# A change to a kernel

A Trainium2 kernel in raw Bass. Each change is traced through the code before it is run; then its result is given, and at the end why.

## The inputs

The reference program's inputs, by name, type and shape:

~~~text
x: float32 [8, 128, 512]
ctx_4096: float32 [8, 128, 512]
g_xattn: float32 [2]
g_ffn: float32 [2]
L0_xattn_Wq: float32 [512, 4096]
L0_xattn_Wk: float32 [512, 1024]
L0_xattn_Wv: float32 [512, 1024]
L0_xattn_Wo: float32 [4096, 512]
L0_xattn_q_norm_w: float32 [128]
L0_xattn_k_norm_w: float32 [128]
L0_ffn_w_gate: float32 [1376, 512]
L0_ffn_w_up: float32 [1376, 512]
L0_ffn_w_down: float32 [512, 1376]
L1_ffn_router_w: float32 [512, 16]
L1_ffn_router_b: float32 [16]
L1_ffn_router_bias: float32 [16]
L1_ffn_ew1: float32 [16, 512, 128]
L1_ffn_eb1: float32 [16, 128]
L1_ffn_ew2: float32 [16, 512, 128]
L1_ffn_eb2: float32 [16, 128]
L1_ffn_ew3: float32 [16, 128, 512]
L1_ffn_eb3: float32 [16, 512]
L1_ffn_sw1: float32 [512, 256]
L1_ffn_sb1: float32 [256]
L1_ffn_sw2: float32 [512, 256]
L1_ffn_sb2: float32 [256]
L1_ffn_sw3: float32 [256, 512]
L1_ffn_sb3: float32 [512]
~~~

## The kernel

This version passes the check below. Parts that the changes do not touch are left out, as marked.

~~~python
from contextlib import ExitStack
import concourse.bass as bass
from concourse import mybir
F32 = mybir.dt.float32
F32R = mybir.dt.float32r
ALU = mybir.AluOpType
ACT = mybir.ActivationFunctionType
AX = mybir.AxisListType
BF16 = mybir.dt.bfloat16
I32 = mybir.dt.int32
I8 = mybir.dt.int8
U32 = mybir.dt.uint32
P = 128
D = 512
KC = D // P
NB = 8
G = 8
R = 4
PAIRS = NB // 2
# ... lines 20 to 27 left out
E = 16
EG = 4
TOP = 2
SHARED = 2
BLOCKS = NB * TOP
TILES = BLOCKS + E - 1
TL = 32
# ... lines 35 to 37 left out
CTX_SCALE = float(P) ** -0.5
# ... lines 39 to 44 stand in the diff
        def sb(name, shape, dt=F32):
            return top.enter_context(nc.sbuf_tensor(name, shape, dt))
        def sem(name):
            return top.enter_context(nc.semaphore(name))
        x_sb = sb("x_sb", [P, NB, D])
        ident = sb("ident", [P, P])
# ... lines 51 to 55 left out
        ln_mv = [sb(f"ln_mv{i}", [P, NB, 2]) for i in range(2)]
# ... lines 57 to 59 left out
        router_wr = sb("router_wr", [P, KC, E])
        router_wh = sb("router_wh", [P, KC, E], F32R)
# ... lines 62 to 67 left out
        pos_row = sb("pos_row", [P, P])
# ... lines 69 to 76 left out
        sel = sb("sel", [P, P])
        sel_t = sb("sel_t", [P, TL + 2], F32R)
# ... lines 79 to 81 left out
        place_id = sb("place_id", [P, TOP * NB])
        start = nc.sbuf_base
        at = [start]
        def put(name, shape, dt=F32):
            size = 4
            for n in shape[1:]:
                size *= n
            t = nc.alloc_sbuf_tensor_at(name, shape, dt, offset=at[0])
            at[0] += -(-size // 32) * 32
            return t
# ... lines 92 to 117 left out
        here = at[0]
        ctx_raw = put("ctx_raw", [P, KC, NB * P])
        at[0] = here
# ... lines 121 to 124 left out
        at[0] = start
# ... lines 126 to 139 left out
        tr_end, at[0] = at[0], tr_at
        twice = put("twice", [P, 2, 2 * D], I32)
        whole = put("whole", [P, 2, 2 * D], I8)
        at[0] = tr_end
        stage_at = at[0]
        at[0] = stage_at - NB * P * 4
        gate_t = put("gate_t", [P, NB * P], F32R)
        at[0] = gu_at
        s_raw = put("s_raw", [P, SHARED, EW])
        at[0] = gu_at - 2 * EW * 4
        weights_at = at[0]
        y_back = put("y_back", [P, NB, TOP * D])
        at[0] = stage_at
# ... lines 153 to 168 stand in the diff
        at[0] += 2 * D * 4 + 2 * D * 4
        bias_t = put("bias_t", [P, EW // 2], F32R)
        inner_at = at[0]
        expert_0_at = inner_at + SHARED * 2 * D * 4
        at[0] = start
        x_cols = put("x_cols", [P, BLOCKS * D])
        at[0] = start + 8 * D * 4
        s_rows = put("s_rows", [P, 4, D])
        moved = [(expert_0_at - weights_at) // 4, (expert_1_at - weights_at) // 4]
        at[0] = weights_at
        weights = put("weights", [P, max(moved) + EW])
        at[0] = inner_at
        iq = put("iq", [P, CH, NB * P], F32R)
        silu_gate = put("silu_gate", [P, 2, D])
        at[0] = inner_at
        at[0] = gu_at + SHARED * EW * 4
        e12_hi = put("e12_hi", [P, 2, 2 * KC, P], F32R)
        e12_lo = put("e12_lo", [P, 2, 2 * KC, P], F32R)
        at[0] = inner_at + 2 * SHARED * 2 * D * 4
# ... lines 188 to 190 left out
        e_h = put("e_h", [P, 2, D])
        h_hi = put("h_hi", [P, SHARED, 2, D], F32R)
        h_lo = put("h_lo", [P, SHARED, 2, D], F32R)
        logits_t = put("logits_t", [E, 2, 4 * P])
        here = at[0]
        at[0] = inner_at
        block_w = put("block_w", [P, 2, 2 * D])
        at[0] = inner_at + 2 * SHARED * 2 * D * 4
        y_rows = put("y_rows", [P, 2, D])
        at[0] = e_h_at + 2 * D * 4
        diagonal = put("diagonal", [P, len(PE_TILES) * TOP, P])
        at[0] = here
        r_score, r_masked, r_work, r_rest, r_both, slot = (
            put(n, [P, NB, E]) for n in ("r_score", "r_masked", "r_work", "r_rest", "r_both", "slot"))
        here = at[0]
# ... lines 206 to 223 stand in the diff
        g_silu = put("g_silu", [P, 2, P])
        g_ht = put("g_ht", [P, 2, P])
        bank = [top.enter_context(nc.psum_tensor(f"bank{i}", [P, 512], F32)) for i in range(8)]
        ln_rows = [first_rows, moe_rows]
# ... lines 228 to 235 left out
        x_loaded = [sem(f"x_loaded{i}") for i in range(PAIRS)]
# ... lines 237 to 240 left out
        ctx_loaded = [sem(f"ctx_loaded{i}") for i in range(PAIRS)]
# ... lines 242 to 247 left out
        ln_transposed = [sem(f"ln_transposed{i}") for i in range(2)]
        ln_hi_ready = [sem(f"ln_hi_ready{i}") for i in range(2)]
        ln_lo_ready = [sem(f"ln_lo_ready{i}") for i in range(2)]
# ... lines 251 to 272 left out
        s_loaded = sem("s_loaded")
# ... lines 274 to 282 stand in the diff
        x_rows_turned, x_cols_ready = sem("x_rows_turned"), sem("x_cols_ready")
        g_done, g_silu_ready, g_ht_ready = sem("g_done"), sem("g_silu_ready"), sem("g_ht_ready")
        block_w_ready = sem("block_w_ready")
# ... lines 286 to 292 stand in the diff
        wd_hi_ready = sem("wd_hi_ready")
# ... lines 294 to 306 left out
        context_done = sem("context_done")
# ... lines 308 to 315 stand in the diff
        e_lo_ready = sem("e_lo_ready")
# ... lines 317 to 319 left out
        h_hi_ready = sem("h_hi_ready")
        h_lo_ready = sem("h_lo_ready")
# ... lines 322 to 334 stand in the diff
            return eng.matmul(out_ap, a_hi, b_hi, start=False, stop=stop)
        def ln_bank(s, i):
            if s == 0 and NB // 2 <= i < NB:
                return bank[i - 2]
            return bank[6 + i % 2] if s == 0 and NB <= i < 2 * NB else bank[2 * s + i % 2]
        shared_order = ((0, 0), (1, 0), (0, 1), (1, 1))
# ... lines 341 to 366 left out
        def _(sp):
# ... lines 368 to 373 left out
            def load_group(g):
                first = isinstance(g, int)
# ... lines 376 to 436 left out
            def load_weights(first, last):
                for e in range(first, last):
                    at_w = moved[e] if e < 2 else e * EW
                    sp.dma_start(weights[:, at_w:at_w + EW], r_w[e, :, :]).then_inc(weights_loaded, 16)
# ... lines 441 to 449 left out
            load_weights(0, 1)
            load_weights(7, 14)
            sp.wait_ge(x2_ready, 2 * NB)
# ... lines 453 to 469 stand in the diff
            sp.wait_ge(stored, 16 * NB)
        @block.gpsimd
        def _(pool):
            pool.memset(ident[:, :], 0.0).then_inc(consts_ready, 1)
# ... lines 474 to 479 left out
            def routing_maps():
# ... lines 481 to 490 left out
                pool.memset(first_step[:, E:E + 1], float(TL)).then_inc(maps_ready, 1)
# ... lines 492 to 494 left out
                pool.memset(sel[:, :], 0.0).then_inc(maps_ready, 1)
# ... lines 496 to 571 left out
            def gu_low(c, j, width):
                pool.wait_ge(gu_hi_ready, c + 1)
                pool.tensor_tensor(gu_lo[:, j, :, :, 0:width].rearrange("p a c n -> p (a c) n"),
                                   gu_raw[:, j, :, :, 0:width].rearrange("p a c n -> p (a c) n"),
                                   gu_hi[:, j, :, :, 0:width].bitcast(F32).rearrange("p a c n -> p (a c) n"),
                                   ALU.subtract).then_inc(gu_lo_ready, 1)
            def wd_low(c, j, width):
                pool.wait_ge(wd_hi_ready, c + 1)
                dst = bass.ds(c, 1)
                pool.tensor_tensor(wd_lo[0:width, dst, :].rearrange("p a n -> p (a n)"), wd_raw[0:width, j, :],
                                   wd_hi[0:width, dst, :].rearrange("p a n -> p (a n)").bitcast(F32),
                                   ALU.subtract).then_inc(wd_lo_ready, 1)
# ... lines 584 to 591 left out
            for t in range(3, NB):
# ... lines 593 to 601 stand in the diff
                                   e12_hi[:, e, :, :].bitcast(F32).rearrange("p c n -> p (c n)"),
                                   ALU.subtract).then_inc(e_lo_ready, 1)
            def outer_low(e):
                pool.wait_ge(e_hi_ready, SHARED + e + 1)
                pool.tensor_tensor(e3_lo[:, e, :], s_raw[:, e, 2 * D:EW], e3_hi[:, e, :].bitcast(F32),
                                   ALU.subtract).then_inc(e_lo_ready, 1)
# ... lines 608 to 615 left out
            def hidden_low(n):
                pool.wait_ge(h_hi_ready, n + 1)
                e, half = shared_order[n]
                pool.tensor_tensor(h_lo[:, e, half, :], e_h[:, n % 2, :], h_hi[:, e, half, :].bitcast(F32),
                                   ALU.subtract).then_inc(h_lo_ready, 1)
# ... lines 621 to 623 left out
            pool.wait_ge(ln_transposed[0], 3 * NB)
            pool.memset(first_rows[:, :, :], 0.0).then_inc(gate_step, 1)
# ... lines 626 to 632 stand in the diff
            pool.wait_ge(gate_step, 4)
# ... lines 634 to 643 stand in the diff
                    .then_inc(x_rows_loaded[j % 4], 16)
            def scatter(j):
                pool.wait_ge(y_rows_ready, j + 1)
                pool.indirect_dma_start(y_dram[:, :], bass.IndirectOffsetOnAxis(ap=place_i[:, j:j + 1], axis=0),
                                        y_rows[:, j % 2, :], None, bounds_check=TOP * NB * P - 1, oob_is_err=False)\
                    .then_inc(y_stored[j % 2], 16)
            for j in range(4):
                gather(j)
            pool.wait_ge(tokens_ready, 2)
# ... lines 653 to 658 left out
        def _(act):
            def ln_high(i, dst, s=0):
                act.wait_ge(ln_transposed[s], i + 1)
                act.activation(dst, ln_bank(s, i)[:, :].rearrange("p (c n) -> p c n", c=KC), ACT.Copy)\
                   .then_inc(ln_hi_ready[s], 1)
            def wkv_high(g):
                act.wait_ge(wkv_loaded, g * 16 + 16)
                act.wait_ge(kv_done, g * (2 * PAIRS))
                act.activation(wkv_hi[:, :, :], wkv_raw[:, :, :], ACT.Copy).then_inc(wkv_hi_ready, 1)
            def wq_high(g):
                act.wait_ge(wq_loaded, g * 16 + 16)
                act.wait_ge(q_done, g * (2 * PAIRS))
                for h in range(R):
                    cols = slice(h * HD, h * HD + HD)
                    act.activation(wq_hi[:, :, cols], wq_raw[:, :, cols], ACT.Copy).then_inc(wq_hi_ready, 1)
            def wo_high(g):
                act.wait_ge(wo_loaded, g * 16 + 16)
                act.wait_ge(y_done, g * NB)
                for h in range(R):
                    act.activation(wo_hi[:, h, :], wo_raw[:, h, :], ACT.Copy).then_inc(wo_hi_ready, 1)
# ... lines 679 to 826 left out
            def outer_high(e):
                act.activation(e3_hi[:, e, :], s_raw[:, e, 2 * D:EW], ACT.Copy).then_inc(e_hi_ready, 1)
            def silu_of(n):
                e, half = shared_order[n]
                act.wait_ge(h_done, 2 * n + 1)
                if n >= 2:
                    act.wait_ge(h_lo_ready, n - 1)
                act.activation(e_h[:, n % 2, :], inner_bank(n, 0)[:, :], ACT.Silu, bias=b12[:, e, 0:1]).then_inc(silu_ready, 1)
            def hidden_high(n):
                e, half = shared_order[n]
                act.wait_ge(h_ready, n + 1)
                act.activation(h_hi[:, e, half, :], e_h[:, n % 2, :], ACT.Copy).then_inc(h_hi_ready, 1)
            def shared_rows(t):
                act.wait_ge(e_done, t + 1)
# ... lines 841 to 847 stand in the diff
# ... lines 848 to 859 left out
            def copy_logits(half):
                act.wait_ge(router_done, half + 1)
                act.activation(logits_t[:, half, :], route_bank[half][0:E, :], ACT.Copy).then_inc(logits_copied, 1)
            for s in range(NB + 3):
# ... lines 864 to 869 left out
# ... lines 870 to 876 stand in the diff
                        act.wait_ge(context_done, s - 1)
                    act.activation(sim[:, :], bank[6][:, 0:P], ACT.Exp, bias=sim_bias[:, :], scale=CTX_SCALE,
                                   accum_out=sim_sum[:, :]).then_inc(sim_exp, 1)
# ... lines 880 to 895 left out
            act.activation(gate_rows_of[:, :, 0:2, 0:E].bitcast(F32R),
                           gate_rows_of[:, :, 2, 0:E].unsqueeze(2).broadcast_to([P, NB, 2, E]), ACT.Copy)\
               .then_inc(gate_step, 1)
            hidden_high(2)
# ... lines 900 to 907 stand in the diff
# ... lines 908 to 910 left out
# ... lines 911 to 917 stand in the diff
# ... lines 918 to 924 left out
            def take_y(j):
                act.wait_ge(r_done, j + 1)
                if j >= 2:
                    act.wait_ge(y_stored[j % 2], 16 * (j // 2))
                act.activation(y_rows[:, j % 2, :], bank[6 + j % 2][:, :], ACT.Copy).then_inc(y_rows_ready, 1)
# ... lines 930 to 932 left out
            for j in range(TILES):
                if j + 1 < TILES:
                    routed_silu(j + 1)
# ... lines 936 to 941 stand in the diff
                act.wait_ge(sum_copied, n + 1)
                act.dma_start(out[t, :, :], x_sb[:, t, :]).then_inc(stored, 16)
        @block.vector
        def _(dve):
            def ln_stats_of(i, t, s=0):
                dve.bn_stats(ln_stats[s][:, i % NB, :], x_sb[:, t, :]).then_inc(ln_stat[s], 1)
                dve.wait_ge(ln_stat[s], 3 * i + 1)
                dve.bn_aggr(ln_mv[s][:, i % NB, :], ln_stats[s][:, i % NB, :]).then_inc(ln_stat[s], 1)
                dve.wait_ge(ln_stat[s], 3 * i + 2)
                dve.tensor_scalar(ln_var[s][:, i % NB, :], ln_mv[s][:, i % NB, 1:2], LN_EPS, None, ALU.add)\
# ... lines 952 to 962 stand in the diff
                dve.tensor_tensor(lo, ln_bank(s, i)[:, :].rearrange("p (c n) -> p c n", c=KC), hi.bitcast(F32),
                                  ALU.subtract).then_inc(ln_lo_ready[s], 1)
# ... lines 965 to 970 left out
            def k_norm(pair):
# ... lines 972 to 974 left out
                for i in range(4):
                    dve.tensor_tensor_reduce(k_junk[:, i, :], k_rows[:, i, :], k_rows[:, i, :], 1.0 / HD, 0.0, ALU.mult,
                                             ALU.add, k_ss[:, i:i + 1]).then_inc(k_ss_ready, 1)
                dve.wait_ge(k_ss_ready, pair * 4 + 4)
                dve.tensor_scalar(k_var[:, :], k_ss[:, :], RMS_EPS, None, ALU.add).then_inc(k_var_ready, 1)
# ... lines 980 to 1202 left out
            def step(ins):
                steps[0] += 1
                ins.then_inc(router_step, 1)
                dve.wait_ge(router_step, steps[0])
# ... lines 1207 to 1282 left out
            def router_choice():
                step(dve.tensor_scalar(r_low[:, :, :], r_above[:, :, :], EG_KEPT - 0.5, LOW, ALU.is_gt, ALU.mult))
                step(dve.tensor_tensor(by_group(r_masked), by_group(r_score), spread(r_low[:, :, :], E // EG), ALU.add))
                first_of_largest(r_masked[:, :, :], E, r_work[:, :, :], r_pick[:, 0, :, :], pick_order[:, 0:NB])
                step(dve.scalar_tensor_tensor(out=r_rest[:, :, :], in0=r_pick[:, 0, :, :], scalar=LOW,
# ... lines 1288 to 1299 stand in the diff
                                              in1=pos_row[:, 0:E], op0=ALU.min, op1=ALU.add))
                step(dve.tensor_scalar(sel_from[:, :], first_step[:, 0:E], token_id[:, 0:1], None, ALU.is_le))
                for col in (0, 32):
                    dve.scalar_tensor_tensor(out=sel[:, col:col + E], in0=first_step[:, 1:E + 1], scalar=token_id[:, 0:1],
                                             in1=sel_from[:, :], op0=ALU.is_gt, op1=ALU.mult).then_inc(sel_step, 1)
            def places():
                step(dve.tensor_tensor(slot[:, :, :], start_slot[:, :].unsqueeze(1).broadcast_to([P, NB, E]),
                                       bank[6][:, 0:NB * E].rearrange("p (t e) -> p t e", e=E), ALU.add))
                step(dve.tensor_tensor(r_mult[:, :, :, :], r_pick[:, :, :, :],
                                       slot[:, :, :].unsqueeze(1).broadcast_to([P, TOP, NB, E]), ALU.mult))
                step(dve.tensor_reduce(dest[:, :].rearrange("p (c t) -> p c t", c=TOP), r_mult[:, :, :, :], AX.X, ALU.add))
                step(dve.tensor_scalar(dest_block[:, :], dest[:, :], 0.5 - P / 2, 1.0 / P, ALU.add, ALU.mult))
# ... lines 1312 to 1348 stand in the diff
                step(dve.tensor_tensor(r_mult[:, :, :, :], r_pick[:, :, :, :],
                                       gates[:, :, :].unsqueeze(1).broadcast_to([P, TOP, NB, E]), ALU.mult))
                step(dve.tensor_reduce(slot_gates[:, :].rearrange("p (c t) -> p c t", c=TOP), r_mult[:, :, :, :], AX.X,
                                       ALU.add))
            def hidden(n):
                e, half = shared_order[n]
                dve.wait_ge(silu_ready, n + 1)
# ... lines 1356 to 1365 stand in the diff
            def routed_hidden(j):
# ... lines 1367 to 1369 left out
                dve.scalar_tensor_tensor(out=g_ht[:, j % 2, :], in0=bank[j % 2][:, P:2 * P], scalar=block_b[:, 1, j:j + 1],
                                         in1=g_silu[:, j % 2, :], op0=ALU.add, op1=ALU.mult).then_inc(g_ht_ready, 1)
            def take_weights(j):
# ... lines 1373 to 1378 left out
                at_w = dve.value_load(offset_i[0:1, j:j + 1], min_val=0, max_val=max(moved))
                dve.tensor_copy(block_w[:, j % 2, :], weights[:, bass.ds(at_w, 2 * D)]).then_inc(block_w_ready, 1)
            def take_biases():
                dve.wait_ge(tokens_done, 2)
                dve.wait_ge(h_lo_ready, 3)
                dve.tensor_copy(block_b[:, :, :].rearrange("p c n -> p (c n)"), bank[6][:, P:P + 2 * TL])\
                    .then_inc(offset_ready, 1)
            def gate_diagonals():
                dve.wait_ge(e_done, NB)
                for t in PE_TILES:
                    for c in range(TOP):
                        col = c * NB + t
                        dve.tensor_scalar(diagonal[:, PE_TILES.index(t) * TOP + c, :], ident[:, :],
# ... lines 1392 to 1399 stand in the diff
            take_logits(0)
# ... lines 1401 to 1403 left out
            router_groups()
# ... lines 1405 to 1419 stand in the diff
                routed_hidden(j)
                if j + 2 < TILES:
# ... lines 1422 to 1431 left out
        def _(pe):
            pe.wait_ge(consts_ready, 6)
# ... lines 1434 to 1440 stand in the diff
                half = i // 2
# ... lines 1442 to 1465 left out
            def kv_half(g, p, half):
                pair = g * PAIRS + p
                first = isinstance(pair, int) and pair == 0 and half == 0
                if half == 0:
                    if p == 0:
                        pe.wait_ge(wkv_lo_ready, 1 if first else 2 * g + 2)
# ... lines 1472 to 1664 left out
            def context(t):
# ... lines 1666 to 1669 left out
                pe.matmul(bank[7][:, :], sim[:, :], ctx_rows[:, t % 2, :], start=True, stop=True)\
# ... lines 1671 to 1677 stand in the diff
                    pe.wait_ge(silu_ready, 1)
# ... lines 1679 to 1689 left out
            def inner_part(n, i, chunks=range(KC)):
                e, half = shared_order[n]
                if i == 0 and 0 in chunks:
                    pe.wait_ge(e_lo_ready, e + 1)
                    if n >= 2:
                        pe.wait_ge(h_ready, n - 1)
                tok = slice(half * D, half * D + D)
                for k in chunks:
                    mm = three(pe, inner_bank(n, i)[:, :], e12_hi[:, e, i * KC + k, :], e12_lo[:, e, i * KC + k, :],
                               xt_hi[:, k, tok], xt_lo[:, k, tok], k == 0, k == KC - 1)
                if KC - 1 in chunks:
                    mm.then_inc(h_done, 1)
            def outer(t):
                half, tok = t // 4, slice(t % 4 * P, t % 4 * P + P)
                if t % 4 == 0:
                    pe.wait_ge(e_lo_ready, 2 * SHARED)
                    pe.wait_ge(h_lo_ready, 2 * half + 2)
# ... lines 1707 to 1713 stand in the diff
                if t < 2:
                    pe.wait_ge(gate_step, 8)
                pe.matmul(bank[4 + t % 2][:, :], gate_t[:, t * P:t * P + P], bias_t[:, 2 * P:EW // 2],
                          start=False, stop=True).then_inc(e_done, 1)
            def turn_gates():
# ... lines 1719 to 1721 left out
                for t in range(NB):
# ... lines 1723 to 1729 stand in the diff
                for back in range(1, NB + 1):
# ... lines 1731 to 1749 stand in the diff
                pe.matmul(bank[6][0:1, 0:TL], expert_at[0:E, :], sel_t[0:E, 0:TL].bitcast(F32), start=True,
                          stop=True)
                pe.matmul(bank[6][0:1, TL:2 * TL], block_at[0:E, 0:1], sel_t[0:E, 0:TL].bitcast(F32), start=True,
# ... lines 1753 to 1758 stand in the diff
                    pe.wait_ge(x_cols_ready, j - 1)
                else:
                    pe.wait_ge(h_ready, 2 * SHARED)
                for c in range(KC):
                    mm = pe.transpose(bank[2 + j % 2][:, c * P:c * P + P], x_rows[:, j % 4, c * P:c * P + P], ident[:, :])
                mm.then_inc(x_rows_turned, 1)
            def routed_inner(j):
                if j < BLOCKS:
# ... lines 1767 to 1791 left out
            for s in range(NB + 2):
# ... lines 1793 to 1810 left out
                if s == NB - 1:
                    pe.wait_ge(down_cut, 4 * (NB - 1) + 2)
                    inner_part(0, 0, range(0, 2))
                if s == NB:
# ... lines 1815 to 1838 stand in the diff
            pe.wait_ge(logits_ready, 2)
# ... lines 1840 to 1853 stand in the diff
            def load_offset(j):
                at_weights.append(pe.value_load(offset_i[0:1, j:j + 1], min_val=0, max_val=max(moved)))
                at_cols.append(pe.value_load(offset_i[0:1, TL + j:TL + j + 1], min_val=0, max_val=min(j, BLOCKS - 1) * D))
# ... lines 1857 to 1862 left out
            for j in range(TILES):
# ... lines 1864 to 1868 left out
                if j + 4 < TILES:
# ... lines 1870 to 1879 stand in the diff
                mm.then_inc(summed, 1)
def kernel(**inputs):
# ... lines 1882 to 1924 left out
    rows_dram = nc.dram_tensor("rows_dram", (NB * P, D), F32, kind="Internal").ap()
    y_dram = nc.dram_tensor("y_dram", (TOP * NB * P, D), F32, kind="Internal").ap()
    build(nc, rows_dram=rows_dram, y_dram=y_dram, out=out, **args)
    r = run_bass_kernel_spmd(nc, [arrays], core_ids=[0])
    return r.results[0]["out"]
~~~

## The check

Each version is built for the chip and then run in the instruction-level simulator with its race detector on. The run must end, and the outputs must be finite and agree with the reference within bounds. A version can fail by a data race, a semaphore race, a deadlock, NaN or inf, wrong values, a read of memory that it has not written, or a refusal by the build. The simulator fills memory that was never written with NaN and refuses most reads of bytes that still belong to an earlier tile. The race detector takes semaphore waits and drains, with what follows from them, as order. Queue order serves between TensorE's matmuls and transposes, except in the row-tile case below; on another engine it does not order a compute instruction's write after an earlier compute instruction's read, whatever the distance. It also counts as data races, when nothing orders them, two engines on one PSUM bank and 32-partition quadrant, reads included; two matmuls from different row tiles of one tiling mode into one bank and quadrant; and two Pool instructions in which different Q7 cores both read or both write the same 16 partitions, the cores being counted from each operand's start partition. A wait on an engine's compute instruction covers its earlier compute instructions. Most reads of SBUF or PSUM bytes last written under another tensor's name are refused, padding included.

## Change 1, to the kernel above

~~~diff
--- before.py
+++ after.py
@@ -39,6 +39,7 @@
 LOW = -3.0e38
 EG_KEPT = 2
 PE_TILES = (2, 5)
+LOADS = ((0, 1), (1, 1), (2, 2), (4, 2), (6, 1), (7, 1))
 def build(nc, x, ctx, ctx_t, g_xattn, g_ffn, wq, wkv, wo, q_w, k_w, w_gate, w_up, w_down, router_w, router_b,
           router_bias, s_w, s_b12, r_w, e_b, rows_dram, y_dram, out):
     with ExitStack() as top:
@@ -153,16 +154,12 @@
         ctx_rows = put("ctx_rows", [P, 2, D])
         ctx_cols = put("ctx_cols", [P, 2, KC, P])
         q3 = put("q3", [P, KC, P])
-        sim = put("sim", [P, P])
         rows_at = at[0]
         bias_raw = put("bias_raw", [P, EW // 2])
         at[0] = rows_at
-        moe_rows = put("moe_rows", [P, 2, D])
-        sim_max, sim_bias = put("sim_max", [P, 1]), put("sim_bias", [P, 1])
-        sim_sum, sim_inv = put("sim_sum", [P, 1]), put("sim_inv", [P, 1])
+        moe_rows = put("moe_rows", [P, 3, D])
         at[0] = stage_at
         at_pos = put("at_pos", [P, TOP * NB, P], F32R)
-        at_token = put("at_token", [P, TOP * NB, BLOCKS + TL], F32R)
         at[0] = stage_at
         x_rows = put("x_rows", [P, 4, D])
         expert_1_at = at[0]
@@ -206,18 +203,24 @@
         at[0] = here - 5 * NB * E * 4
         at_block = put("at_block", [P, TOP * NB, BLOCKS])
         at[0] = here
+        sim = put("sim", [P, P])
+        at[0] = here
         r_pick = put("r_pick", [P, TOP, NB, E])
         r_mult = put("r_mult", [P, TOP, NB, E])
         r_gmax, r_above, r_low = (put(n, [P, NB, EG]) for n in ("r_gmax", "r_above", "r_low"))
         r_over, r_same = (put(n, [P, NB, EG, EG]) for n in ("r_over", "r_same"))
         r_stat = put("r_stat", [P, NB])
         pick_order = put("pick_order", [P, TOP * NB])
+        sim_max, sim_bias = put("sim_max", [P, 1]), put("sim_bias", [P, 1])
+        sim_sum, sim_inv = put("sim_sum", [P, 1]), put("sim_inv", [P, 1])
+        at[0] -= 4 * 32
         start_slot, start_block, sel_from = (put(n, [P, E]) for n in ("start_slot", "start_block", "sel_from"))
         first_step = put("first_step", [P, E + 1])
         slots_before = put("slots_before", [P, E, E])
         dest, dest_block, dest_pos, dest_step = (put(n, [P, TOP * NB]) for n in ("dest", "dest_block", "dest_pos",
                                                                                  "dest_step"))
-        at[0] = expert_1_at + 4 * D * 2
+        at[0] = inner_at
+        at_token = put("at_token", [P, TOP * NB, BLOCKS + TL], F32R)
         at_step = put("at_step", [P, TOP * NB, TL])
         at[0] = e_h_at
         block_b = put("block_b", [P, 2, TL])
@@ -274,9 +277,9 @@
         weights_loaded = sem("weights_loaded")
         bias_step = sem("bias_step")
         diagonal_ready, summed, sum_copied = sem("diagonal_ready"), sem("summed"), sem("sum_copied")
-        rows_stored = [sem(f"rows_stored{i}") for i in range(2)]
+        rows_stored = [sem(f"rows_stored{i}") for i in range(3)]
         maps_ready = sem("maps_ready")
-        chosen_ready, ranks_done, sel_step = (sem(n) for n in ("chosen_ready", "ranks_done", "sel_step"))
+        rank_step, sel_step = (sem(n) for n in ("rank_step", "sel_step"))
         offset_ready = sem("offset_ready")
         places_ready, tokens_done, tokens_ready = sem("places_ready"), sem("tokens_done"), sem("tokens_ready")
         x_rows_loaded = [sem(f"x_rows_loaded{i}") for i in range(4)]
@@ -286,7 +289,7 @@
         gate_step = sem("gate_step")
         r_done, y_rows_ready = sem("r_done"), sem("y_rows_ready")
         y_stored = [sem(f"y_stored{i}") for i in range(2)]
-        y_loaded = [sem(f"y_loaded{i}") for i in range(PAIRS)]
+        y_loaded = [sem(f"y_loaded{i}") for i in range(len(LOADS))]
         r_added = sem("r_added")
         gu_hi_ready = sem("gu_hi_ready")
         gu_lo_ready = sem("gu_lo_ready")
@@ -308,8 +311,7 @@
         x3_ready = sem("x3_ready")
         router_done = sem("router_done")
         logits_ready = sem("logits_ready")
-        router_w_hi = sem("router_w_hi")
-        router_w_ready = sem("router_w_ready")
+        router_w_step = sem("router_w_step")
         router_step = sem("router_step")
         router_exp = sem("router_exp")
         e_hi_ready = sem("e_hi_ready")
@@ -322,13 +324,25 @@
         e_done = sem("e_done")
         e_rows_ready = sem("e_rows_ready")
         e_added = sem("e_added")
-        e_direct = sem("e_direct")
         logits_copied = sem("logits_copied")
         logits_turned = sem("logits_turned")
         moe_small_loaded = sem("moe_small_loaded")
         silu_gate_ready = [sem(f"silu_gate_ready{i}") for i in range(2)]
         inter_ready = [sem(f"inter_ready{i}") for i in range(2)]
         dve_tiles = [t for t in range(NB) if t not in PE_TILES]
+        def rows_are_stored(eng):
+            for i in range(3):
+                eng.wait_ge(rows_stored[i], 16 * len(range(i, NB, 3)))
+        def load_y(eng, some):
+            for i in range(2):
+                eng.wait_ge(y_stored[i], 16 * ((TILES + 1 - i) // 2))
+            for n in some:
+                t, count = LOADS[n]
+                eng.dma_start(y_back[:, t:t + count, :],
+                              y_dram[t * TOP * P:(t + count) * TOP * P, :].rearrange("(t p c) n -> p t (c n)", t=count, c=TOP))\
+                   .then_inc(y_loaded[n], 16)
+        def load_of(t):
+            return max(n for n, (first, _) in enumerate(LOADS) if first <= t)
         def three(eng, out_ap, a_hi, a_lo, b_hi, b_lo, start, stop):
             eng.matmul(out_ap, a_lo, b_hi, start=start, stop=False)
             eng.matmul(out_ap, a_hi, b_lo, start=False, stop=False)
@@ -453,17 +467,12 @@
             load_weights(14, E)
             sp.wait_ge(e_lo_ready, 2 * SHARED)
             load_weights(2, 4)
+            sp.wait_ge(ln_transposed[1], NB)
+            rows_are_stored(sp)
+            load_weights(1, 2)
             sp.wait_ge(h_done, 4 * SHARED)
             load_weights(4, 7)
-            sp.wait_ge(tokens_done, 1)
-            load_weights(1, 2)
-            for i in range(2):
-                sp.wait_ge(y_stored[i], 16 * ((TILES + 1 - i) // 2))
-            for t in range(NB):
-                if t >= 4:
-                    sp.wait_ge(y_loaded[t % 4], 16)
-                sp.dma_start(y_back[:, t, :], y_dram[t * TOP * P:(t + 1) * TOP * P, :].rearrange("(p c) n -> p (c n)", c=TOP))\
-                  .then_inc(y_loaded[t % 4], 16)
+            load_y(sp, range(0, len(LOADS), 2))
             for n, t in enumerate(dve_tiles):
                 sp.wait_ge(r_added, TOP * (n + 1))
                 sp.dma_start(out[t, :, :], x_sb[:, t, :]).then_inc(stored, 16)
@@ -593,9 +602,9 @@
                 ln_root(NB + t)
             wd_low(0, 0, P)
             chunks(pool, next_low)
-            pool.wait_ge(router_w_hi, 1)
+            pool.wait_ge(router_w_step, 1)
             pool.tensor_tensor(router_wl[:, :, :], router_wr[:, :, :], router_wh[:, :, :].bitcast(F32),
-                               ALU.subtract).then_inc(router_w_ready, 1)
+                               ALU.subtract).then_inc(router_w_step, 1)
             def inner_low(e):
                 pool.wait_ge(e_hi_ready, e + 1)
                 pool.tensor_tensor(e12_lo[:, e, :, :].rearrange("p c n -> p (c n)"), s_raw[:, e, 0:2 * D],
@@ -626,7 +635,7 @@
             pool.wait_ge(gate_step, 1)
             pool.memset(gate_rows_of[:, :, 0:2, E:SELF], 1.0).then_inc(gate_step, 1)
             hidden_low(1)
-            pool.wait_ge(chosen_ready, 1)
+            pool.wait_ge(rank_step, 1)
             pool.wait_ge(gate_step, 2)
             pool.tensor_tensor(gate_rows_of[:, :, 2, 0:E], chosen_b[:, 0:NB, :], r_score[:, :, :], ALU.mult)\
                 .then_inc(gate_step, 1)
@@ -634,10 +643,8 @@
             pool.tensor_tensor(gate_rows_of[:, :, 2, 0:E], gate_rows_of[:, :, 2, 0:E], gate_rows_of[:, :, 0, 0:E],
                                ALU.subtract).then_inc(gate_step, 1)
             hidden_low(2)
-            hidden_low(3)
             pool.wait_ge(tokens_ready, 1)
-            for i in range(2):
-                pool.wait_ge(rows_stored[i], 8 * NB)
+            rows_are_stored(pool)
             def gather(j):
                 pool.indirect_dma_start(x_rows[:, j % 4, :], None, rows_dram[:, :],
                                         bass.IndirectOffsetOnAxis(ap=token_i[:, j:j + 1], axis=0))\
@@ -841,7 +848,7 @@
                 act.activation(s_rows[:, t, :], bank[4 + t % 2][:, :], ACT.Copy, scale=gate_rows[:, 3:4])\
                    .then_inc(e_rows_ready, 1)
             act.wait_ge(moe_small_loaded, 16 * 7)
-            act.activation(router_wh[:, :, :], router_wr[:, :, :], ACT.Copy).then_inc(router_w_hi, 1)
+            act.activation(router_wh[:, :, :], router_wr[:, :, :], ACT.Copy).then_inc(router_w_step, 1)
             act.activation(bias_t[:, :], bias_raw[:, :], ACT.Copy).then_inc(bias_step, 1)
             def down_whole(t):
                 cols = slice(t % 2 * D, t % 2 * D + D)
@@ -870,7 +877,7 @@
                 if 0 <= s - 3 < NB:
                     t = s - 3
                     ln_high(t, xt_hi[:, :, t * P:t * P + P], 1)
-                    act.dma_start(rows_dram[t * P:t * P + P, :], moe_rows[:, t % 2, :]).then_inc(rows_stored[t % 2], 16)
+                    act.dma_start(rows_dram[t * P:t * P + P, :], moe_rows[:, t % 3, :]).then_inc(rows_stored[t % 3], 16)
                 if 0 <= s - 1 < NB:
                     act.wait_ge(sim_bias_ready, s)
                     if s >= 2:
@@ -900,8 +907,7 @@
             for half in range(2):
                 act.wait_ge(gate_step, 6)
                 act.activation(gate_t[:, half * D:half * D + D], bank[half][:, :], ACT.Copy).then_inc(gate_step, 1)
-            for i in range(2):
-                act.wait_ge(rows_stored[i], 8 * NB)
+            rows_are_stored(act)
             shared_rows(0)
             shared_rows(1)
             silu_of(3)
@@ -911,7 +917,7 @@
             def take_x_cols(j):
                 act.wait_ge(x_rows_turned, j + 1)
                 if j == 8:
-                    act.wait_ge(e_added, 4)
+                    act.wait_ge(e_added, NB)
                 act.activation(x_cols[:, j * D:j * D + D], bank[2 + j % 2][:, :], ACT.Copy)\
                    .then_inc(x_cols_ready, 1)
             def routed_silu(j):
@@ -936,6 +942,7 @@
                 if j + 2 < BLOCKS:
                     take_x_cols(j + 2)
                 take_y(j)
+            load_y(act, range(1, len(LOADS), 2))
             for n, t in enumerate(PE_TILES):
                 act.wait_ge(summed, n + 1)
                 act.activation(x_sb[:, t, :], bank[n][:, :], ACT.Copy).then_inc(sum_copied, 1)
@@ -952,11 +959,12 @@
                    .then_inc(ln_stat[s], 1)
             def ln_rows_of(i, t, s=0):
                 dve.wait_ge(ln_rstd_ready[s], i + 1)
-                if i >= 2:
-                    dve.wait_ge(ln_transposed[s], i - 1)
+                ring = 2 if s == 0 else 3
+                if i >= ring:
+                    dve.wait_ge(ln_transposed[s], i + 1 - ring)
                     if s == 1:
-                        dve.wait_ge(rows_stored[i % 2], 16 * (i // 2))
-                dve.tensor_scalar(ln_rows[s][:, i % 2, :], x_sb[:, t, :], ln_mv[s][:, i % NB, 0:1],
+                        dve.wait_ge(rows_stored[i % 3], 16 * (i // 3))
+                dve.tensor_scalar(ln_rows[s][:, i % ring, :], x_sb[:, t, :], ln_mv[s][:, i % NB, 0:1],
                                   ln_rstd[s][:, i % NB, :], ALU.subtract, ALU.mult).then_inc(ln_row_ready[s], 1)
             def ln_low(i, hi, lo, s=0):
                 dve.wait_ge(ln_hi_ready[s], i + 1)
@@ -1288,12 +1296,13 @@
                                               in1=r_masked[:, :, :], op0=ALU.mult, op1=ALU.add))
                 first_of_largest(r_rest[:, :, :], E, r_work[:, :, :], r_pick[:, 1, :, :], pick_order[:, NB:TOP * NB])
                 dve.tensor_tensor(chosen_b[:, 0:NB, :], r_pick[:, 0, :, :], r_pick[:, 1, :, :], ALU.add)\
-                    .then_inc(chosen_ready, 1)
-            def step_ranges():
-                dve.wait_ge(ranks_done, 1)
+                    .then_inc(rank_step, 1)
+            def start_slots():
+                dve.wait_ge(rank_step, 2)
                 step(dve.tensor_tensor(slots_before[:, :, :], tri[:, :, :],
                                        bank[6][:, NB * E:NB * E + E].unsqueeze(1).broadcast_to([P, E, E]), ALU.mult))
                 step(dve.tensor_reduce(start_slot[:, :], slots_before[:, :, :], AX.X, ALU.add))
+            def step_ranges():
                 step(dve.tensor_scalar(start_block[:, :], start_slot[:, :], 0.5 - P / 2, 1.0 / P, ALU.add, ALU.mult))
                 step(dve.tensor_scalar(start_block[:, :], start_block[:, :], ROUND, ROUND, ALU.add, ALU.subtract))
                 step(dve.scalar_tensor_tensor(out=first_step[:, 0:E], in0=start_block[:, :], scalar=float(BLOCKS - 1),
@@ -1312,37 +1321,39 @@
                 step(dve.tensor_scalar(dest_block[:, :], dest_block[:, :], ROUND, ROUND, ALU.add, ALU.subtract))
                 step(dve.scalar_tensor_tensor(out=dest_pos[:, :], in0=dest_block[:, :], scalar=-float(P), in1=dest[:, :],
                                               op0=ALU.mult, op1=ALU.add))
-                take_selection()
-                step(dve.scalar_tensor_tensor(out=dest_step[:, :], in0=dest_block[:, :], scalar=float(E),
-                                              in1=pick_order[:, :], op0=ALU.add, op1=ALU.subtract))
                 dve.wait_ge(x3_ready, NB)
-                for i in range(2):
-                    dve.wait_ge(rows_stored[i], 8 * NB)
+                rows_are_stored(dve)
                 dve.wait_ge(ln_transposed[1], NB)
                 step(dve.tensor_tensor(at_block[:, :, :], pos_row[:, 0:BLOCKS].unsqueeze(1).broadcast_to([P, TOP * NB, BLOCKS]),
                                        dest_block[:, :].unsqueeze(2).broadcast_to([P, TOP * NB, BLOCKS]), ALU.is_equal))
-                step(dve.tensor_tensor(at_step[:, :, :], pos_row[:, 0:TL].unsqueeze(1).broadcast_to([P, TOP * NB, TL]),
-                                       dest_step[:, :].unsqueeze(2).broadcast_to([P, TOP * NB, TL]), ALU.is_equal))
                 for c in range(TOP):
                     some = slice(c * NB, c * NB + NB)
                     dve.tensor_tensor(at_token[:, some, 0:BLOCKS], at_block[:, some, :],
                                       token_id[:, :].unsqueeze(2).broadcast_to([P, NB, BLOCKS]), ALU.mult)\
                         .then_inc(places_ready, 1)
-                    dve.tensor_tensor(at_token[:, some, BLOCKS:BLOCKS + TL], at_step[:, some, :],
-                                      place_id[:, some].unsqueeze(2).broadcast_to([P, NB, TL]), ALU.mult)\
-                        .then_inc(places_ready, 1)
                     dve.tensor_tensor(at_pos[:, some, :], pos_row[:, :].unsqueeze(1).broadcast_to([P, NB, P]),
                                       dest_pos[:, some].unsqueeze(2).broadcast_to([P, NB, P]), ALU.is_equal)\
                         .then_inc(places_ready, 1)
+            def step_places():
+                step(dve.scalar_tensor_tensor(out=dest_step[:, :], in0=dest_block[:, :], scalar=float(E),
+                                              in1=pick_order[:, :], op0=ALU.add, op1=ALU.subtract))
+                step(dve.tensor_tensor(at_step[:, :, :], pos_row[:, 0:TL].unsqueeze(1).broadcast_to([P, TOP * NB, TL]),
+                                       dest_step[:, :].unsqueeze(2).broadcast_to([P, TOP * NB, TL]), ALU.is_equal))
+                dve.tensor_tensor(at_token[:, :, BLOCKS:BLOCKS + TL], at_step[:, :, :],
+                                  place_id[:, :].unsqueeze(2).broadcast_to([P, TOP * NB, TL]), ALU.mult)\
+                    .then_inc(places_ready, 1)
             def take_selection():
                 dve.wait_ge(sel_step, 3)
-                dve.tensor_copy(sel_t[:, :], bank[7][:, 0:TL + 2]).then_inc(sel_step, 1)
+                dve.tensor_copy(sel_t[:, :], bank[6][:, 4 * TL + P:5 * TL + P + 2]).then_inc(sel_step, 1)
             def take_tokens():
                 dve.wait_ge(tokens_done, 1)
                 dve.tensor_copy(token_i[:, :], bank[7][:, 64:64 + BLOCKS]).then_inc(tokens_ready, 1)
-                dve.wait_ge(tokens_done, 2)
+            def take_places():
+                dve.wait_ge(tokens_done, 3)
                 dve.tensor_scalar(place_i[:, :], bank[7][:, 64 + BLOCKS:64 + BLOCKS + TL], float(NOWHERE), None, ALU.add)\
                     .then_inc(tokens_ready, 1)
+            def take_offsets():
+                dve.wait_ge(tokens_done, 2)
                 dve.tensor_copy(offset_i[:, :], bank[6][0:1, 0:2 * TL]).then_inc(offset_ready, 1)
             def gate_slots():
                 step(dve.tensor_scalar(gates[:, :, :], r_score[:, :, :], gate_rows[:, 3:4], None, ALU.mult))
@@ -1356,10 +1367,15 @@
                 dve.wait_ge(h_done, 2 * n + 2)
                 dve.scalar_tensor_tensor(out=e_h[:, n % 2, :], in0=inner_bank(n, 1)[:, :], scalar=b12[:, e, 1:2],
                                          in1=e_h[:, n % 2, :], op0=ALU.add, op1=ALU.mult).then_inc(h_ready, 1)
+            def hidden_low(n):
+                e, half = shared_order[n]
+                dve.wait_ge(h_hi_ready, n + 1)
+                dve.tensor_tensor(h_lo[:, e, half, :], e_h[:, n % 2, :], h_hi[:, e, half, :].bitcast(F32),
+                                  ALU.subtract).then_inc(h_lo_ready, 1)
             def add_shared(t):
                 dve.wait_ge(e_done, t + 1)
                 dve.scalar_tensor_tensor(out=x_sb[:, t, :], in0=bank[4 + t % 2][:, :], scalar=gate_rows[:, 3:4],
-                                         in1=x_sb[:, t, :], op0=ALU.mult, op1=ALU.add).then_inc(e_direct, 1)
+                                         in1=x_sb[:, t, :], op0=ALU.mult, op1=ALU.add).then_inc(e_added, 1)
             def add_shared_rows(t):
                 dve.wait_ge(e_rows_ready, t + 1)
                 dve.tensor_tensor(x_sb[:, t, :], s_rows[:, t, :], x_sb[:, t, :], ALU.add).then_inc(e_added, 1)
@@ -1392,8 +1408,8 @@
                                           slot_gates[:, col:col + 1], None, ALU.mult).then_inc(diagonal_ready, 1)
             def add_routed(c, t):
                 n = TOP * dve_tiles.index(t) + c
-                dve.wait_ge(y_loaded[t % 4], 16 * (t // 4 + 1))
-                dve.wait_ge(r_added, n) if c else dve.wait_ge(e_added, t + 1) if t < 4 else dve.wait_ge(e_direct, t - 3)
+                dve.wait_ge(y_loaded[load_of(t)], 16)
+                dve.wait_ge(r_added, n) if c else dve.wait_ge(e_added, NB)
                 dve.scalar_tensor_tensor(out=x_sb[:, t, :], in0=y_back[:, t, c * D:c * D + D],
                                          scalar=slot_gates[:, c * NB + t:c * NB + t + 1], in1=x_sb[:, t, :],
                                          op0=ALU.mult, op1=ALU.add).then_inc(r_added, 1)
@@ -1405,15 +1421,21 @@
             hidden(1)
             router_choice()
             hidden(2)
+            start_slots()
+            places()
             step_ranges()
-            places()
+            take_tokens()
             hidden(3)
-            take_tokens()
+            take_selection()
+            take_offsets()
+            hidden_low(3)
+            step_places()
             take_biases()
+            take_places()
+            add_shared(4)
+            add_shared(5)
             take_weights(0)
             take_weights(1)
-            add_shared(4)
-            add_shared(5)
             add_shared(6)
             add_shared(7)
             for j in range(TILES):
@@ -1434,7 +1456,7 @@
             def turn_rows(i, s=0):
                 pe.wait_ge(ln_row_ready[s], i + 1)
                 for c in range(KC):
-                    mm = pe.transpose(ln_bank(s, i)[:, c * P:c * P + P], ln_rows[s][:, i % 2, c * P:c * P + P],
+                    mm = pe.transpose(ln_bank(s, i)[:, c * P:c * P + P], ln_rows[s][:, i % (2 if s == 0 else 3), c * P:c * P + P],
                                       ident[:, :])
                 mm.then_inc(ln_transposed[s], 1)
             def kv_tile(pair, p, i, halves=False):
@@ -1671,7 +1693,7 @@
                   .then_inc(context_done, 1)
             def route(half):
                 pe.wait_ge(ln_lo_ready[1], 4 * half + 4)
-                pe.wait_ge(router_w_ready, 1)
+                pe.wait_ge(router_w_step, 2)
                 if half == 0:
                     pe.wait_ge(down_cut, 4 * (NB - 2) + 2)
                 else:
@@ -1707,7 +1729,7 @@
                 if 2 <= t < 6:
                     pe.wait_ge(e_rows_ready, t - 1)
                 if t >= 6:
-                    pe.wait_ge(e_direct, t - 5)
+                    pe.wait_ge(e_added, t - 5)
                 for e in range(SHARED):
                     three(pe, bank[4 + t % 2][:, :], h_hi[:, e, half, tok], h_lo[:, e, half, tok], e3_hi[:, e, :],
                           e3_lo[:, e, :], e == 0, False)
@@ -1723,7 +1745,7 @@
                     mm = pe.transpose(bank[t // 4][:, t % 4 * P:t % 4 * P + P], rows[:, t, :], ident[:, :])
                 mm.then_inc(gate_step, 1)
             def rank_tokens():
-                pe.wait_ge(chosen_ready, 1)
+                pe.wait_ge(rank_step, 1)
                 width = (NB + 1) * E
                 pe.matmul(bank[6][:, 0:width], before_t[:, :], chosen_b[:, :, :].rearrange("p t e -> p (t e)"),
                           start=True, stop=False)
@@ -1731,19 +1753,20 @@
                     mm = pe.matmul(bank[6][:, back * E:width], ones_b[:, :],
                                    chosen_b[:, 0:NB + 1 - back, :].rearrange("p t e -> p (t e)"), start=False,
                                    stop=(back == NB))
-                mm.then_inc(ranks_done, 1)
+                mm.then_inc(rank_step, 1)
             def turn_selection():
                 pe.wait_ge(sel_step, 2)
-                pe.transpose(bank[7][:, 0:TL + 2], sel[0:TL + 2, :], ident[0:TL + 2, 0:TL + 2])\
+                pe.transpose(bank[6][:, 4 * TL + P:5 * TL + P + 2], sel[0:TL + 2, :], ident[0:TL + 2, 0:TL + 2])\
                     .then_inc(sel_step, 1)
             def gather_tokens():
+                for c in range(TOP):
+                    pe.wait_ge(places_ready, 2 * c + 2)
+                    for q in range(c * NB, c * NB + NB):
+                        mm = pe.matmul(bank[7][:, 64:64 + BLOCKS], at_pos[:, q, :], at_token[:, q, 0:BLOCKS],
+                                       start=(q == 0), stop=(q == TOP * NB - 1))
+                mm.then_inc(tokens_done, 1)
+            def gather_offsets():
                 pe.wait_ge(sel_step, 4)
-                for c in range(TOP):
-                    pe.wait_ge(places_ready, 3 * c + 3)
-                    for q in range(c * NB, c * NB + NB):
-                        mm = pe.matmul(bank[7][:, 64:64 + BLOCKS + TL], at_pos[:, q, :], at_token[:, q, :], start=(q == 0),
-                                       stop=(q == TOP * NB - 1))
-                mm.then_inc(tokens_done, 1)
                 for i in range(2):
                     pe.matmul(bank[6][:, P + i * TL:P + i * TL + TL], bias_t[:, i * P:i * P + P], sel_t[:, 0:TL],
                               start=True, stop=True)
@@ -1753,6 +1776,13 @@
                           stop=False)
                 pe.matmul(bank[6][0:1, TL:2 * TL], block_at[0:1, 1:2], pos_row[0:1, 0:TL], start=False,
                           stop=True).then_inc(tokens_done, 1)
+            def gather_places():
+                pe.wait_ge(places_ready, 2 * TOP + 1)
+                pe.wait_ge(tokens_ready, 1)
+                for q in range(TOP * NB):
+                    mm = pe.matmul(bank[7][:, 64 + BLOCKS:64 + BLOCKS + TL], at_pos[:, q, :],
+                                   at_token[:, q, BLOCKS:BLOCKS + TL], start=(q == 0), stop=(q == TOP * NB - 1))
+                mm.then_inc(tokens_done, 1)
             def turn_x_rows(j):
                 pe.wait_ge(x_rows_loaded[j % 4], 16 * (j // 4 + 1))
                 if j >= 2:
@@ -1815,24 +1845,23 @@
                     inner_part(0, 0, range(3, KC))
                 if s == NB + 1:
                     pe.wait_ge(ln_hi_ready[0], 3 * NB)
-                    inner_part(0, 1, range(0, 2))
+                    inner_part(0, 1)
+                    pe.wait_ge(ln_lo_ready[1], NB - 1)
+                    inner_part(1, 0, range(0, 1))
                 if 0 <= s - 2 < NB:
                     if s - 2 >= 2:
                         pe.wait_ge(ln_lo_ready[1], s - 3)
                     turn_rows(s - 2, 1)
                 if 0 <= s - 1 < NB:
                     context(s - 1)
-            inner_part(0, 1, range(2, KC))
-            pe.wait_ge(ln_lo_ready[1], NB - 1)
-            inner_part(1, 0, range(0, 1))
+            inner_part(1, 0, range(1, 2))
             turn_logits(0)
-            inner_part(1, 0, range(1, 2))
+            inner_part(1, 0, range(2, KC))
             route(1)
-            inner_part(1, 0, range(2, 3))
+            pe.wait_ge(ln_lo_ready[1], NB)
+            inner_part(1, 1, range(0, 1))
             turn_logits(1)
-            inner_part(1, 0, range(3, KC))
-            pe.wait_ge(ln_lo_ready[1], NB)
-            inner_part(1, 1)
+            inner_part(1, 1, range(1, KC))
             inner_part(2, 0)
             inner_part(2, 1)
             inner_part(3, 0)
@@ -1840,14 +1869,17 @@
             pe.wait_ge(bias_step, 3)
             rank_tokens()
             inner_part(3, 1)
-            turn_selection()
             turn_gates()
             outer(0)
             outer(1)
             outer(2)
             gather_tokens()
+            turn_selection()
             outer(3)
-            for t in range(4, NB):
+            gather_offsets()
+            outer(4)
+            gather_places()
+            for t in range(5, NB):
                 outer(t)
             pe.wait_ge(offset_ready, 1)
             at_weights, at_cols = [], []
@@ -1870,10 +1902,10 @@
                     load_offset(j + 4)
             for n, t in enumerate(PE_TILES):
                 pe.wait_ge(diagonal_ready, TOP * (n + 1))
-                pe.wait_ge(e_added, t + 1) if t < 4 else pe.wait_ge(e_direct, t - 3)
+                pe.wait_ge(e_added, NB)
                 pe.wait_ge(r_done, TILES)
                 pe.matmul(bank[n][:, :], ident[:, :], x_sb[:, t, :], start=True, stop=False)
-                pe.wait_ge(y_loaded[t % 4], 16 * (t // 4 + 1))
+                pe.wait_ge(y_loaded[load_of(t)], 16)
                 for c in range(TOP):
                     mm = pe.matmul(bank[n][:, :], diagonal[:, n * TOP + c, :], y_back[:, t, c * D:c * D + D], start=False,
                                    stop=(c == TOP - 1))
~~~

### Trace

1. Hunks in order.
 - `LOADS` is added: y loads of 1,1,2,2,1,1 tiles, one semaphore each.
 - Layout: `sim` and the `sim_*` scalars move beside the router scratch. `moe_rows` grows to 3 slots. `at_token` and `at_step` move to `inner_at`.
 - Semaphores: `rows_stored` x3. `rank_step` replaces `chosen_ready`/`ranks_done`. `router_w_step` replaces two. `e_direct` folds into `e_added`.
 - Helpers: `rows_are_stored`, `load_y`, `load_of`.
 - SP: expert 1 loads earlier, and y loads are split between SP and ACT.
 - Pool: `hidden_low(3)` leaves Pool.
 - ACT: ring 3, and `take_x_cols(8)` waits `e_added` 8.
 - DVE: `ln_rows_of` ring 3. `start_slots`, `step_places`, `take_places`, `take_offsets` and a DVE `hidden_low` are split out, and the sequence is reordered.
 - PE: selection moves to bank 6, gathers split in three, inner parts and outers reordered.

2. Sizes at the stage. `ctx_rows` 4096, `ctx_cols` 4096 and `q3` 2048 put `rows_at` at stage+10240. `moe_rows` 3*2048 = 6144 ends at stage+16384. `bias_t` starts at stage + x_rows 8192 + 8192 = 16384. It fits exactly.

3. Ring of 3: does a slot get rewritten early? Tile 3 waits `ln_transposed[1]` >= 1 and `rows_stored[0]` >= 16. Tile 7 waits `ln_transposed[1]` >= 5 and `rows_stored[1]` >= 32 (tiles 1 and 4). Final counts are 48, 48, 32, as `16 * len(range(i, NB, 3))` gives. `turn_rows` and the store both use `% 3`. Closed.

4. Expert 1's early load covers the range from stage+8192, over `q3` and `moe_rows`. SP first waits `ln_transposed[1]` 8. On PE the last turn (s=9) follows `context(7)` (s=8), so it covers the earlier PE reads. `rows_are_stored(sp)` covers the DMA readers. `at_token`, the former tenant, has moved. Closed for the printed readers.

5. `at_token` 16*48*4 = 3072 plus `at_step` 2048 is 5120 bytes at `inner_at`, below `expert_0_at` (8192 above it). `block_w` shares those bytes. `take_weights(0)` follows `take_places`, which waits `tokens_done` 3, the end of `gather_places`; the last `at_token` reader is done. Closed.

6. `sim` shares bytes with `r_pick`, written in `router_choice`. That needs both halves of the logits, and `turn_logits` stands after the loop holding every `context`. Later use is ordered. Any earlier tenants of that spot would lie in left-out lines, so nothing is concluded about them.

7. Bank 6: ranks use columns 0 to 143, and the selection transpose uses 256 to 289. `turn_selection` waits `sel_step` 2, given after `start_slots` and `places` read bank 6. `gather_offsets` waits `sel_step` 4, after `take_selection`. In bank 7, `gather_places` waits `tokens_ready` 1, after `take_tokens` read it. The `start=True` clears has_written bits, not data, as the Trainium skill's PSUM page states, and no group there is open. Closed.

8. Merged `e_added`: `outer(6)` waits 1 and must mean `add_shared(4)`. On DVE, `add_shared(4)` to `(7)` precede the TILES loop, and the row adds are not printed before it. All increments are DVE's. `take_x_cols(8)` waits 8, which includes the four row adds. Closed as printed.

9. `rank_step`: DVE gives 1; PE waits 1 before its matmuls and gives 2. `router_w_step`: ACT gives 1, Pool waits 1 and gives 2. Each pair is chained, so no wait can be met by a different increment.

10. Deadlock walk. DVE `take_tokens` needs `gather_tokens`, after `outer(2)`, which needs `shared_rows(0)`. `hidden(3)` needs `silu_of(3)`, after `shared_rows(1)`, hence `outer(1)`. `take_offsets` needs `gather_offsets`, which needs `take_selection`, earlier on DVE. `outer(4)` needs `h_lo_ready` 4, hence `hidden_low(3)`, which follows `take_offsets`, whose source precedes `outer(4)` on PE. `gather_places` needs `step_places`, before `take_biases`. No printed cycle. The advanced `inner_part(1, 0, range(0, 1))` needs `ln_lo_ready[1]` 7, from tile 6 turned at s=8. Its `e_lo_ready` 2 depends on left-out ACT lines.

11. y loads: `load_of(3)` is 2 and `load_of(5)` is 3, both correct. The view `(t p c) n -> p t (c n)` matches `[P, count, 2D]`. Each y semaphore has one DMA. Both issuers wait all `y_stored`. Closed.

12. `h_lo_ready` now has two producers. Pool runs `hidden_low(0)`, `(1)`, `(2)`, while DVE runs `hidden_low(3)`. Who can meet each of these waits?
 - `silu_of(3)` waits 2. DVE's increment needs `h_hi_ready` 4, hence `h_ready` 4, hence `silu_of(3)`. Only Pool's 0 and 1 can meet it.
 - `outer(0)` waits 2; it precedes `silu_of(3)` through `shared_rows(0)`. Unambiguous.
 - `outer(4)` waits 4, all of them. Unambiguous.
 - `take_biases`: `dve.wait_ge(h_lo_ready, 3)`, issued after DVE's `hidden_low(3)`. The value 3 may be Pool 0, 1 plus DVE's 3.

13. Does anything order Pool's `hidden_low(2)` before DVE's `hidden_low(3)`? Pool issues it after the subtract giving `gate_step` 5. `turn_gates` and `gate_t` need that subtract, which precedes `hidden_low(2)`, so they do not cover it. `hidden_high(3)` waits only `h_ready` 4. `silu_of(3)` needs 2. Pool's later `tokens_ready` wait and gathers feed `x_rows_loaded`, which no printed line before `take_biases` awaits. `tokens_done` 2 comes from `gather_offsets`, before `outer(4)`, the first wait for 4. So no printed edge exists; ACT lines 908 to 910 are left out.

14. Consequence: `block_b` is put at `e_h_at`, 256 bytes over `e_h[:, 0, :]`. `hidden_low(2)` reads `e_h[:, 0, :]` on Pool. The wait for 3 was meant to guard exactly that read; while all four increments were Pool's, 3 named `hidden_low(2)`. Now DVE's own increment can satisfy it with Pool's read still pending. The engines are independent and synchronise only through semaphores, as the Trainium skill's architecture page states.

15. Ranking. The wait for 3 is reached whenever `take_biases` runs, and DVE's own increment can meet it before Pool's third. The overwrite of `e_h` by `block_b` is the data race behind it and follows the wait. Unseen earlier tenants under `sim` and unseen ACT order rank lower. Forecast: the check reports a semaphore race on `h_lo_ready`, with a data race the next most likely report.

Verdict before the run: it fails with a semaphore race (chance of passing: 13 in 100).

### Result

The version failed with a data race.

~~~text
RaceCondition: Single-core race (core 0)
WRITE(block_b_158) without proper synchronization with prior op READ(e_h_119) which is Pool instruction #240, but this WRITE is only synchronized with Pool instructions through #239.
Prior Instruction I-665 :  PL TensorTensor wait:S[h_hi_ready]>=3 out=[dt.float32r@h_lo_121_set+512:[[2048, 128], [1, 512]]] in=[dt.float32@e_h_119_set:[[1024, 128], [1, 512]], dt.float32@h_hi_120_set+512:[[2048, 128], [1, 512]]] op=AluOpType.subtract  update:S[h_lo_ready]++1
Current Instruction I-4175 : DVE TensorCopy wait:S[h_lo_ready]>=3 out=[dt.float32@block_b_158_set:[[64, 128], [1, 64]]] in=[dt.float32@bank6_set+128:[[512, 128], [1, 64]]]  update:S[offset_ready]++1
~~~

## Trying a fix

Steps 12 to 14 found this fault. Pool instruction #240 is `hidden_low(2)`: it reads `e_h` after `h_hi_ready` 3. I-4175 is the copy in `take_biases`, which overwrites those bytes with `block_b` after `h_lo_ready` 3, a count the DVE increment can complete. Waiting for 4 includes Pool's third increment. Mended too: `at_pos` and `x_rows` share 8192 bytes at `stage_at`, yet `gather(j)` starts before `gather_places` reads `at_pos`.

~~~diff
--- before.py
+++ after.py
@@ -645,4 +645,5 @@
             hidden_low(2)
             pool.wait_ge(tokens_ready, 1)
+            pool.wait_ge(tokens_done, 3)
             rows_are_stored(pool)
             def gather(j):
@@ -1397,5 +1398,5 @@
             def take_biases():
                 dve.wait_ge(tokens_done, 2)
-                dve.wait_ge(h_lo_ready, 3)
+                dve.wait_ge(h_lo_ready, 4)
                 dve.tensor_copy(block_b[:, :, :].rearrange("p c n -> p (c n)"), bank[6][:, P:P + 2 * TL])\
                     .then_inc(offset_ready, 1)
~~~

All four increments of `h_lo_ready` are needed for 4, so `hidden_low(2)` has ended before `block_b` is written. Pool's wait for `tokens_done` 3 puts the gathers after every `at_pos` read. No printed cycle arises: `gather_places` needs `outer(4)`, whose `h_lo_ready` 4 comes from Pool instructions before the new wait and from DVE's `hidden_low(3)`. Risk remains in unseen tenants of `inner_at` and of the bytes of `sim`, and in left-out waits. Chance of passing: 72 in 100.

The patched version passed the check.

The pass confirms that the patched version is free of both races in the check; it was not run on a chip. The wait for 4 adds only the missing order. No run tested the `tokens_done` 3 wait alone. It closes the `at_pos` overlap but gives up the early start of the first four gathers, which no longer overlap `gather_places`. Placing those rows or `at_pos` in bytes free at that time would keep it.

## Why change 1 failed

The deciding rule is arithmetic in the code: a count names a producer only if no other increment can fill it. Before the change Pool made all four increments, in its own order, so 3 could only mean that `hidden_low(2)` had ended.

The second fault's rule is that a signal given after one reader of shared bytes does not cover a later reader. Before the change one pass made every `at_pos` read before `tokens_done` 1, and so before the gathers.

A chip is exposed to the first race too. The Trainium skill's architecture page says that engines synchronise only through semaphores and calls unsynced access a real hazard. If DVE's write lands before Pool's read, the first 64 columns of that `h_lo` slice are computed from biases.

The trace in hindsight. Steps 12 to 14 found the pair and the cause. Step 15 went wrong: "the check reports a semaphore race on `h_lo_ready`". It ranked the wait for 3 ahead of the overwrite. Yet step 14 had already shown two accesses to the same bytes with nothing printed to order them, which is a data race.

Step 7 closed `gather_places` on its banks alone and missed its operand `at_pos`. `at_pos` and `x_rows` both start at `stage_at` and both take 8192 bytes per partition. In the failing version `gather(0)` to `gather(3)` write `x_rows` after `tokens_ready` 1, and `gather_places` reads `at_pos` after the same value: a second unordered pair, which no run showed by itself.

To carry over. When one of several increments of a semaphore moves to another engine, recheck every wait below the total and the bytes it guards. When a pass that reads shared bytes is split, check that every overwrite of those bytes is ordered after the last part that reads them, not only after an earlier part's signal.
